# A change to a kernel

A Trainium2 kernel in raw Bass. Each change is traced through the code before it is run; then its result is given, and at the end why.

## The inputs

From the reference program:

~~~python
kernel_name = 'mk_recurrent_d1_jaxref_r8_b316b1'
~~~

The reference program's inputs, by name, type and shape:

~~~text
L0_attn_u: float32 [4, 256, 256]
L0_attn_W_in: float32 [1156, 256]
L0_attn_W_conv: float32 [640, 1, 4]
L0_attn_b_conv: float32 [640]
L0_attn_dt_bias: float32 [4]
L0_attn_A_log: float32 [4]
L0_attn_D: float32 [4]
L0_attn_norm_w: float32 [512]
L0_attn_W_out: float32 [256, 512]
L0_ffn_wg: float32 [256, 8]
L0_ffn_fc1_w: float32 [8, 256, 1024]
L0_ffn_fc1_b: float32 [8, 1024]
L0_ffn_fc2_w: float32 [8, 1024, 256]
L0_ffn_fc2_b: float32 [8, 256]
~~~

## The kernel

This version passes the check below. Parts that the changes do not touch are left out, as marked.

~~~python
from contextlib import ExitStack
import concourse.bass as bass
from concourse import mybir
F32 = mybir.dt.float32
BF16 = mybir.dt.bfloat16
I32 = mybir.dt.int32
U32 = mybir.dt.uint32
ALU = mybir.AluOpType
ACT = mybir.ActivationFunctionType
AX_X = mybir.AxisListType.X
P = 128
TAPS = 4
EPS = 1e-5
DROPPED = float(1 << 20)
def layer(nc, x, w_in_t, w_small, head_params, channel_params, w_out_t,
          fc1_w, fc1_b, fc2_w, fc2_b, out):
    TOKENS, DM = x.shape
    KD = DM // P
    TILES = TOKENS // P
    HEADS = head_params.shape[1] // 3
    DI = w_out_t.shape[0]
    HT = DI // P
    STATE = (w_in_t.shape[1] - 2 * DI - HEADS) // 2
    EXPERTS, _, HIDDEN = fc1_w.shape
    FT = HIDDEN // P
    CHOICES = 2
    CAP = CHOICES * TOKENS // EXPERTS
    SLOTS = EXPERTS * CAP
    CH = CAP // P
    REC = DM + 2
    SPAN = 512
    SPANS = TOKENS // SPAN
    TPS = SPAN // P
    SEQ = 256
    NSMALL = HEADS + EXPERTS
    CTILES = HT + 1
    assert HT == HEADS and STATE == 64 and CH == 2 and KD == 2
    slots_dram = nc.dram_tensor("expert_slots", [SLOTS, REC], F32).ap()
    moe_dram = nc.dram_tensor("moe_rows", [TOKENS, DM], F32).ap()
    with ExitStack() as ctx:
        def sb(name, shape, dt=F32):
            return ctx.enter_context(nc.sbuf_tensor(name, shape, dt))
        def sem(name):
            return ctx.enter_context(nc.semaphore(name))
        bank = [ctx.enter_context(nc.psum_tensor(f"bank{i}", [P, 512], F32)) for i in range(8)]
        x_sb = sb("x_sb", [P, TILES, DM])
        rec = sb("rec", [P, CHOICES, TILES, REC])
        xn_t = sb("xn_t", [P, KD, TOKENS])
        win = sb("win", [P, KD, w_in_t.shape[1]])
        wsmall = sb("wsmall", [P, KD, NSMALL])
        heads = sb("heads", [P, 3 * HEADS])
# ... lines 52 to 58 left out
        ident = sb("ident", [P, P])
        later = sb("later", [P, P])
        upto = sb("upto", [P, P])
        ones = sb("ones", [P, STATE])
        before16 = sb("before16", [P, P], BF16)
        ones16 = sb("ones16", [P, P], BF16)
        zeros = sb("zeros", [P, 4 * REC])
# ... lines 66 to 68 left out
        mv = sb("mv", [P, TILES, 2])
        std = sb("std", [P, TILES])
        rstd = sb("rstd", [P, TILES])
        shift = sb("shift", [P, TILES])
# ... lines 73 to 101 left out
        w1 = sb("w1", [P, 2, KD, HIDDEN])
        w2 = sb("w2", [P, 2, FT, DM])
        b1 = sb("b1", [P, 2, FT])
        b2 = sb("b2", [P, 2, DM])
        slots = sb("slots", [P, 2, CH, REC])
        slots_t = sb("slots_t", [P, 2, KD, CAP])
        hid = sb("hid", [P, FT, CAP])
        eo = sb("eo", [P, 2, CH, DM])
        gate = sb("gate", [P, 2, CH])
        row_t = sb("row_t", [P, CH])
        row_i = sb("row_i", [P, 2, CH], I32)
        moe = w1[:, :, :, :].rearrange("p u k f -> p u (k f)").rearrange("p u (t c) -> p u t c", c=DM)
        x_loaded = [sem(f"x_loaded{i}") for i in range(2)]
        small_loaded = sem("small_loaded")
        win_loaded = [sem(f"win_loaded{i}") for i in range(2)]
        wout_loaded = sem("wout_loaded")
        zeros_ready = sem("zeros_ready")
        dram_cleared = sem("dram_cleared")
        masks_ready = sem("masks_ready")
        pool_steps = sem("pool_steps")
# ... lines 122 to 125 left out
        std_ready = sem("std_ready")
        xn_ready = [sem(f"xn_ready{i}") for i in range(2)]
        shift_ready = sem("shift_ready")
        rec_copied = sem("rec_copied")
        xn_t_psum = sem("xn_t_psum")
        xn_t_ready = sem("xn_t_ready")
        small_psum = sem("small_psum")
        exp_in_ready = sem("exp_in_ready")
# ... lines 134 to 158 left out
        cb_ready = sem("cb_ready")
# ... lines 160 to 175 left out
        w_loaded = [[sem(f"w{j}_loaded{u}") for u in range(2)] for j in (1, 2)]
# ... lines 177 to 181 left out
        hid_ready = sem("hid_ready")
        fc2_psum = sem("fc2_psum")
# ... lines 184 to 198 left out
        w1_v = fc1_w.rearrange("e (k p) f -> e p k f", p=P)
        w2_v = fc2_w.rearrange("e (f p) d -> e p f d", p=P)
        HALF = TILES // 2
        STEPS = EXPERTS
# ... lines 203 to 205 left out
        def d_skip(h):
            return heads[:, 2 * HEADS + h:2 * HEADS + h + 1]
        def tap(c, j):
            return chan[:, c * TAPS + j:c * TAPS + j + 1]
        def conv_bias(c):
            return chan[:, CTILES * TAPS + c:CTILES * TAPS + c + 1]
        def norm_w(h):
            return chan[:, CTILES * TAPS + CTILES + h:CTILES * TAPS + CTILES + h + 1]
        Z = [("z", m, n) for n in range(SPANS) for m in range(HT)]
        X = [("xbc", m, n) for n in range(SPANS) for m in [HT] + list(range(HT))]
        PROJ = Z[0:5] + X[0:8] + Z[5:7] + X[8:10]+Z[7:]
        PROJ_BANKS = [0, 1, 4, 5, 6, 7]
        NPB = len(PROJ_BANKS)
        WARM_UP = 14
        DECAY_AT = 6
        PLACES_AT = 5
        XBC = [(i, m, n) for i, (kind, m, n) in enumerate(PROJ) if kind == "xbc"]
        TRANSPOSED, FC1_BANKS, FC2_BANKS, SEG, CB_THEN_Y, OUT_THEN_STATE = 0, [1, 2], [3, 4], 5, 6, 7
        NB1 = len(FC1_BANKS)
        def col0(kind, m):
            return m * P if kind == "z" else DI + m * P
        def convolved(c, n):
            return next(j for j, (_, m, nn) in enumerate(XBC) if (m, nn) == (c, n)) + 1
        block = ctx.enter_context(nc.Block())
        @block.sync
        def _(sp):
            for i in range(2):
                half = slice(i * HALF, (i + 1) * HALF)
                sp.dma_start(x_sb[:, half, :], x_v[:, half, :]).then_inc(x_loaded[i], 16)
            for n in range(2):
                c = slice(n * DI, DI if n == 0 else w_in_t.shape[1])
                sp.dma_start(win[:, :, c], win_v[:, :, c]).then_inc(win_loaded[n], 16)
            sp.wait_ge(zeros_ready, 1)
            for i in range(SLOTS // (4 * P)):
                dst = slots_dram[i * 4 * P:(i + 1) * 4 * P, :].rearrange("(p r) c -> p (r c)", p=P)
                sp.dma_start(dst, zeros[:, :]).then_inc(dram_cleared, 16)
            for i in range(TOKENS // (4 * P)):
                dst = moe_dram[i * 4 * P:(i + 1) * 4 * P, :].rearrange("(p r) c -> p (r c)", p=P)
                sp.dma_start(dst, zeros[:, 0:4 * DM]).then_inc(dram_cleared, 16)
            sp.dma_start(wout[:, :, :], w_out_t.rearrange("(h p) d -> p h d", p=P)).then_inc(wout_loaded, 16)
            def load_weights(e, u):
                sp.dma_start(w1[:, u, :, :], w1_v[e:e + 1].rearrange("e p k f -> (e p) k f")
                             ).then_inc(w_loaded[0][u], 16)
                sp.dma_start(w2[:, u, :, :], w2_v[e:e + 1].rearrange("e p f d -> (e p) f d")
                             ).then_inc(w_loaded[1][u], 16)
                sp.dma_start(b1[:, u, :], fc1_b[e:e + 1].rearrange("e p f -> (e p) f")
                             ).then_inc(bias_loaded[u], 16)
                sp.dma_start(b2[:, u, :], fc2_b[e:e + 1].to_broadcast([P, DM])
                             ).then_inc(bias_loaded[u], 16)
            def load_slots(e, u):
                sp.dma_start(slots[:, u, :, :], slots_v[e:e + 1].rearrange("e p h r -> (e p) h r")
                             ).then_inc(slots_loaded[u], 16)
            load_weights(0, 0)
            load_weights(1, 1)
            for s in scattered:
                sp.wait_ge(s, 16 * CHOICES * TILES // 4)
            load_slots(0, 0)
            load_slots(1, 1)
            for e in range(STEPS - 2):
                sp.wait_ge(slots_t_psum, e + 1)
                sp.wait_ge(slot_info, e + 1)
                load_slots(e + 2, e % 2)
                sp.wait_ge(fc2_psum, (e + 1) * CH)
                sp.wait_ge(fc2_read, CH + (e + 1) * CH)
                load_weights(e + 2, e % 2)
            for u in range(2):
# ... lines 272 to 282 left out
        def _(pool):
            done = [0]
            def step(ins):
                done[0] += 1
                return ins.then_inc(pool_steps, 1)
            nc.gpsimd.memset(zeros[:, :], 0.0).then_inc(zeros_ready, 1)
            step(nc.gpsimd.memset(ident[:, :], 0.0))
            step(nc.gpsimd.memset(later[:, :], 1.0))
            step(nc.gpsimd.memset(upto[:, :], 1.0))
            step(nc.gpsimd.memset(before16[:, :], 1.0))
            pool.wait_ge(pool_steps, 4)
            nc.gpsimd.affine_select(out=ident[:, :], in_=ident[:, :], compare_op=ALU.not_equal, fill=1.0,
                                    base=0, pattern=[[-1, P]], channel_multiplier=1).then_inc(masks_ready, 1)
            nc.gpsimd.affine_select(out=before16[:, :], in_=before16[:, :], compare_op=ALU.is_gt, fill=0.0,
                                    base=0, pattern=[[1, P]], channel_multiplier=-1).then_inc(masks_ready, 1)
            nc.gpsimd.memset(ones16[:, :], 1.0).then_inc(masks_ready, 1)
            nc.gpsimd.iota(prefer[:, :], pattern=[[-1, EXPERTS]], base=EXPERTS, channel_multiplier=0,
                           allow_small_or_imprecise_dtypes=True).then_inc(masks_ready, 1)
            nc.gpsimd.iota(slot0[:, :, :], pattern=[[0, CHOICES * TILES], [CAP, EXPERTS]], base=0,
                           channel_multiplier=0, allow_small_or_imprecise_dtypes=True).then_inc(masks_ready, 1)
            nc.gpsimd.affine_select(out=later[:, :], in_=later[:, :], compare_op=ALU.is_gt, fill=0.0,
                                    base=0, pattern=[[-1, P]], channel_multiplier=1).then_inc(masks_ready, 1)
            nc.gpsimd.affine_select(out=upto[:, :], in_=upto[:, :], compare_op=ALU.is_ge, fill=0.0,
                                    base=0, pattern=[[1, P]], channel_multiplier=-1).then_inc(masks_ready, 1)
            nc.gpsimd.memset(ones[:, :], 1.0).then_inc(masks_ready, 1)
            for k in range(CHOICES):
                nc.gpsimd.iota(rec[:, k, :, DM + 1], pattern=[[P, TILES]], base=1,
                               channel_multiplier=1, allow_small_or_imprecise_dtypes=True
                               ).then_inc(rec_copied, 1)
            for t in range(TILES):
                pool.wait_ge(xn_ready[t % 2], t // 2 + 1)
                nc.gpsimd.tensor_copy(rec[:, 1, t, 0:DM], rec[:, 0, t, 0:DM]).then_inc(rec_copied, 1)
            pool.wait_ge(rec_copied, CHOICES + TILES)
            pool.wait_ge(gates_ready, CHOICES)
            pool.wait_ge(slots_known, 1)
            pool.wait_ge(dram_cleared, 16 * (SLOTS + TOKENS) // (4 * P))
            for q in range(CHOICES * TILES):
                k, t = divmod(q, TILES)
                nc.gpsimd.indirect_dma_start(
                    out=slots_dram, out_offset=bass.IndirectOffsetOnAxis(ap=slot_i[:, q:q + 1].bitcast(U32), axis=0),
                    in_=rec[:, k, t, :], in_offset=None, bounds_check=SLOTS - 1, oob_is_err=False,
                ).then_inc(scattered[q % 4], 16)
            def stage(n):
                now = slice(n * P, (n + 1) * P)
                if n % TPS == 0:
                    pool.wait_ge(conv_read, (n // TPS + 1) * CTILES)
                if n >= 1:
                    pool.wait_ge(last_in_psum, n)
                nc.gpsimd.tensor_copy(x_chunk[:, :, :], xc[:, :, now]).then_inc(chunk_staged, 1)
                nc.gpsimd.tensor_copy(bc_chunk[:, :], bc[:, now]).then_inc(chunk_staged, 1)
                nc.gpsimd.tensor_tensor(
                    a_upto[:, :, :], a_dt[:, n, :].unsqueeze(2).to_broadcast([P, HEADS, P]),
                    upto[:, :].unsqueeze(1).to_broadcast([P, HEADS, P]), ALU.mult).then_inc(a_upto_ready, 1)
# ... lines 336 to 357 left out
        def _(act):
# ... lines 359 to 361 left out
            def act_transposed(t):
                act.wait_ge(xn_t_psum, t + 1)
                nc.scalar.copy(xn_t[:, :, t * P:(t + 1) * P],
                               bank[t % 2][:, 0:KD * P].rearrange("p (k c) -> p k c", k=KD)).then_inc(xn_t_ready, 1)
            for i in range(2):
                half = slice(i * HALF, (i + 1) * HALF)
                act.wait_ge(var_ready, i + 1)
                nc.scalar.activation(std[:, half], stat[:, 9, half], ACT.Sqrt).then_inc(std_ready, 1)
                act.wait_ge(shift_ready, i + 1)
                for t in range(i * HALF + 1, (i + 1) * HALF, 2):
                    nc.scalar.activation(rec[:, 0, t, 0:DM], x_sb[:, t, :], ACT.Identity, bias=shift[:, t:t + 1],
                                         scale=rstd[:, t:t + 1]).then_inc(xn_ready[1], 1)
                for t in range(i * HALF, (i + 1) * HALF):
                    act_transposed(t)
            act.wait_ge(small_loaded, 48)
            nc.scalar.activation(a_exp[:, :], a_log, ACT.Exp).then_inc(exp_out_ready, 1)
            act.wait_ge(exp_in_ready, 1)
            nc.scalar.activation(ex[:, :, :], lg[:, :, :], ACT.Exp).then_inc(exp_out_ready, 1)
            act.wait_ge(exp_in_ready, 2)
            nc.scalar.activation(dtw[:, 2, :, :], dtw[:, 1, :, :], ACT.Exp).then_inc(exp_out_ready, 1)
            def conv_silu(j):
                _, m, n = XBC[j]
                act.wait_ge(conv_ready, j + 1)
                dst = bc[:, n * SPAN:(n + 1) * SPAN] if m == HT else xc[:, m, n * SPAN:(n + 1) * SPAN]
                nc.scalar.activation(dst, conv[:, j % 4, :], ACT.Silu, bias=conv_bias(m)).then_inc(conv_read, 1)
                if m == HT:
                    act.wait_ge(conv_read, j + 1)
                    act.dma_start(c_low[:, n * SPAN:(n + 1) * SPAN], bc[STATE:2 * STATE, n * SPAN:(n + 1) * SPAN]
                                  ).then_inc(c_moved[n], 16)
            j = 0
            for i, (kind, m, n) in enumerate(PROJ):
                if i == PLACES_AT + 4:
                    act.wait_ge(decay_psum, 1)
                    nc.scalar.activation(decay[:, :, :], bank[2][:, 0:TILES * HEADS].rearrange("p (t h) -> p t h", h=HEADS),
                                         ACT.Exp).then_inc(decay_ready, 1)
# ... lines 397 to 407 left out
                    j += 1
            for j in range(len(XBC) - 4, len(XBC)):
                conv_silu(j)
            def act_step(n, pair, u, first=False):
                act.wait_ge(bias_loaded[u], (pair + 1) * 32)
                for f in range(FT):
                    act.wait_ge(fc1_psum, n * FT + f + 1)
                    nc.scalar.activation(hid[:, f, :], bank[FC1_BANKS[f % NB1]][:, 0:CAP], ACT.Gelu,
                                         bias=b1[:, u, f:f + 1]).then_inc(hid_ready, 1)
                    if f == 2 and not first:
                        act_square(n - 1)
                if not first:
                    act_store(n - 1)
                act.wait_ge(seg_psum, n + 1)
                nc.scalar.activation(mix[:, :, :], bank[SEG][:, :].rearrange("p (h l) -> p h l", h=HEADS),
                                     ACT.Exp).then_inc(seg_ready, 1)
                act.wait_ge(last_in_psum, n + 1)
                low = bank[OUT_THEN_STATE][0:STATE, :].rearrange("p (h l) -> p h l", h=HEADS)
                if u == 0:
                    nc.scalar.copy(b_tok[:, :], bank[OUT_THEN_STATE][:, 0:STATE]).then_inc(b_tok_ready, 1)
                    act.wait_ge(state_psum, pair + 1)
                    nc.scalar.copy(state[:, :, :], low).then_inc(state_ready, 1)
                else:
                    nc.scalar.activation(c_dec[:, :, :], low, ACT.Exp).then_inc(cexp_ready, 1)
            def act_square(n):
                act.wait_ge(g_ready, n + 1)
                nc.scalar.square(gsq[:, :, :], g[:, :, :]).then_inc(gsq_ready, 1)
            def act_store(n):
                act.wait_ge(s_psum, n + 1)
                nc.scalar.copy(s_out[:, bass.ds(n, 1), :].rearrange("p a c -> p (a c)"),
                               bank[OUT_THEN_STATE][:, 0:DM + 1]).then_inc(s_ready, 1)
            act_step(0, 0, 0, first=True)
            with act.Fori(0, STEPS // 2 - 1) as i:
                act_step(i * 2 + 1, i, 1)
                act_step(i * 2 + 2, i + 1, 0)
            act_step(STEPS - 1, STEPS // 2 - 1, 1)
            act_square(STEPS - 1)
            act_store(STEPS - 1)
            for i in range(4):
                t = slice(2 * i, 2 * i + 2)
                act.wait_ge(moe_loaded[i], 16)
                nc.scalar.activation(moe[:, 1, t, :], moe[:, 0, t, :], ACT.Silu).then_inc(moe_silu, 1)
        @block.vector
        def _(dve):
            chained = [0]
            def link(ins):
                chained[0] += 1
                ins.then_inc(dve_steps, 1)
                dve.wait_ge(dve_steps, chained[0])
            def step(ins):
                chained[0] += 1
                ins.then_inc(dve_steps, 1)
            V = nc.vector
            def stats(i):
                dve.wait_ge(x_loaded[i], 16)
                for t in range(i * HALF, (i + 1) * HALF):
                    step(V.bn_stats(bn[:, t, :], x_sb[:, t, :]))
                dve.wait_ge(dve_steps, chained[0])
                for t in range(i * HALF, (i + 1) * HALF):
                    step(V.bn_aggr(mv[:, t, :], bn[:, t, :]))
                dve.wait_ge(dve_steps, chained[0])
                half = slice(i * HALF, (i + 1) * HALF)
                V.tensor_scalar(stat[:, 9, half], mv[:, half, 1], EPS, None, ALU.add).then_inc(var_ready, 1)
            def normalise(i):
                half = slice(i * HALF, (i + 1) * HALF)
                dve.wait_ge(std_ready, i + 1)
                link(V.reciprocal(rstd[:, half], std[:, half]))
                V.scalar_tensor_tensor(shift[:, half], mv[:, half, 0], -1.0, rstd[:, half], ALU.mult, ALU.mult
                                       ).then_inc(shift_ready, 1)
                for t in range(i * HALF, (i + 1) * HALF, 2):
                    V.tensor_scalar(rec[:, 0, t, 0:DM], x_sb[:, t, :], mv[:, t, 0:1], rstd[:, t:t + 1],
                                    ALU.subtract, ALU.mult).then_inc(xn_ready[0], 1)
            stats(0)
            normalise(0)
            stats(1)
            normalise(1)
            def over_e(a):
                return a.unsqueeze(2).to_broadcast([P, a.shape[1], EXPERTS])
            small = bank[3][:, 0:TILES * NSMALL].rearrange("p (t c) -> p t c", c=NSMALL)
            logits = small[:, :, HEADS:NSMALL]
# ... lines 488 to 491 left out
            e_, d_, z_, z2, p_ = (dtw[:, n, :, :] for n in (2, 3, 4, 5, 6))
            dve.wait_ge(small_psum, 1)
            dve.wait_ge(small_loaded, 48)
            dve.wait_ge(masks_ready, 8)
            r_count, d_count = [0], [0]
            def r(ins):
                r_count[0] += 1
                ins.then_inc(router_steps, 1)
            def d(ins):
                d_count[0] += 1
                ins.then_inc(dt_steps, 1)
            def after_r():
                dve.wait_ge(router_steps, r_count[0])
            def after_d():
                dve.wait_ge(dt_steps, d_count[0])
# ... lines 507 to 580 left out
            after_r()
            for k in range(CHOICES):
                V.tensor_tensor(rec[:, k, :, DM], top[k], stat[:, 7, :], ALU.mult).then_inc(gates_ready, 1)
            dve.wait_ge(place_psum, 1)
            places = bank[2][:, 0:P].rearrange("p (q e) -> p q e", e=EXPERTS)
            link(V.tensor_scalar(place[:, 0, :, :], places, float(CAP), DROPPED, ALU.is_ge, ALU.mult))
            link(V.tensor_tensor(place[:, 1, :, :], places, place[:, 0, :, :], ALU.add))
# ... lines 588 to 590 left out
            V.tensor_copy(slot_i[:, :], slot_f[:, :]).then_inc(slots_known, 1)
            def dve_slots(e, pair, u):
                dve.wait_ge(slots_t_psum, e + 1)
                V.tensor_copy(slots_t[:, u, :, :], bank[TRANSPOSED][:, :].rearrange("p (k s) -> p k s", k=KD)
                              ).then_inc(slots_t_ready, 1)
                dve.wait_ge(slots_loaded[u], (pair + 1) * 16)
                dve.wait_ge(eo_free, e + 1)
                V.tensor_copy(gate[:, u, :], slots[:, u, :, DM])
                V.tensor_scalar(row_t[:, :], slots[:, u, :, DM + 1], 0.0, DROPPED, ALU.is_equal, ALU.mult
                                ).then_inc(row_step, 1)
                dve.wait_ge(row_step, e + 1)
                V.scalar_tensor_tensor(row_i[:, u, :], slots[:, u, :, DM + 1], -1.0, row_t[:, :],
                                       ALU.add, ALU.add).then_inc(slot_info, 1)
# ... lines 604 to 623 left out
            def dve_step(n, pair, u, first=False, last=False):
# ... lines 625 to 628 left out
                def per_step(a):
                    return a[:, bass.ds(n, 1), :].rearrange("p a h -> p (a h)").unsqueeze(2).to_broadcast([P, HEADS, P])
# ... lines 631 to 643 left out
                                    c_low[:, now].unsqueeze(1).to_broadcast([STATE, HEADS, P]), ALU.mult
                                    ).then_inc(cdec_ready, 1)
                if not last:
                    dve_slots(n + 1, pair + u, 1 - u)
                for h in range(CH):
                    if last and h == CH - 1:
                        dve_gated(n, now)
                    dve.wait_ge(fc2_psum, n * CH + h + 1)
                    V.tensor_tensor(eo[:, u, h, :], bank[FC2_BANKS[h]][:, 0:DM], b2[:, u, :], ALU.add
                                    ).then_inc(fc2_read, 1)
# ... lines 654 to 658 left out
            def dve_gated(n, now):
                dve.wait_ge(y_psum, n + 1)
                for h in range(HT):
                    V.scalar_tensor_tensor(g[:, h, :], xc[:, h, now], d_skip(h), bank[CB_THEN_Y][:, h * P:(h + 1) * P],
                                           ALU.mult, ALU.add).then_inc(y_read, 1)
                dve.wait_ge(y_read, n * HT + HT)
                V.tensor_tensor(g[:, :, :], g[:, :, :], zs[:, :, now], ALU.mult).then_inc(g_ready, 1)
            def sum_squares(n):
                dve.wait_ge(gsq_ready, n + 1)
                V.tensor_reduce(gsum[:, :], gsq[:, :, :].rearrange("p h l -> p l h"), AX_X, ALU.add
                                ).then_inc(gsum_ready, 1)
# ... lines 670 to 699 left out
        def _(pe):
            T = nc.tensor
            pe.wait_ge(zeros_ready, 1)
            for _ in range(WARM_UP):
                T.matmul(bank[7][:, 0:P], zeros[:, 0:P], zeros[:, 0:P], start=True, stop=True)
            pe.wait_ge(masks_ready, 8)
            pe.wait_ge(small_loaded, 48)
            def small_products(t):
                pe.wait_ge(xn_t_ready, t + 1)
                for k in range(KD):
                    last = T.matmul(bank[3][:, t * NSMALL:(t + 1) * NSMALL], xn_t[:, k, t * P:(t + 1) * P],
                                    wsmall[:, k, :], start=(k == 0), stop=(k == KD - 1))
                return last
            for t in range(TILES):
                pe.wait_ge(xn_ready[t % 2], t // 2 + 1)
                if t >= 2:
                    pe.wait_ge(xn_t_ready, t - 1)
                for k in range(KD):
                    last = T.transpose(bank[t % 2][:, k * P:(k + 1) * P], rec[:, 0, t, k * P:(k + 1) * P], ident[:, :])
                last.then_inc(xn_t_psum, 1)
                if t >= 2:
                    small_products(t - 2)
            small_products(TILES - 2)
            small_products(TILES - 1).then_inc(small_psum, 1)
            def place_products():
                pe.wait_ge(hot_ready, 1)
                q = CHOICES * TILES
                rows = hot[:, :, :]
                T.matmul(bank[2][:, 0:q * EXPERTS], before16[:, :], rows.rearrange("p q e -> p (q e)"),
                         start=True, stop=False)
                for n in range(q - 1):
                    dst = bank[2][:, (n + 1) * EXPERTS:q * EXPERTS].rearrange("p (q e) -> p q e", e=EXPERTS)
                    last = T.matmul(dst, ones16[:, :],
                                    hot[:, n, :].unsqueeze(1).to_broadcast([P, q - 1 - n, EXPERTS]),
                                    start=False, stop=(n == q - 2))
                last.then_inc(place_psum, 1)
            def slots_transposed(e, pair, u):
                pe.wait_ge(slots_loaded[u], (pair + 1) * 16)
                for k in range(KD):
                    for h in range(CH):
                        last = T.transpose(bank[TRANSPOSED][:, k * CAP + h * P:k * CAP + (h + 1) * P],
                                           slots[:, u, h, k * P:(k + 1) * P], ident[:, :])
                last.then_inc(slots_t_psum, 1)
            def projected_read(i):
                kind, m, n = PROJ[i]
                if kind == "z":
                    pe.wait_ge(z_ready, Z.index((kind, m, n)) + 1)
                else:
                    pe.wait_ge(conv_ready, convolved(m, n))
            for i, (kind, m, n) in enumerate(PROJ):
                pe.wait_ge(win_loaded[0 if kind == "z" else 1], 16)
                if i == PLACES_AT:
                    place_products()
                if i == PLACES_AT + 4:
                    pe.wait_ge(a_dt_ready, 1)
# ... lines 755 to 762 left out
                for k in range(KD):
                    last = T.matmul(bank[PROJ_BANKS[i % NPB]][:, :], win[:, k, c:c + P], xn_t[:, k, n * SPAN:(n + 1) * SPAN],
                                    start=(k == 0), stop=(k == KD - 1))
                last.then_inc(proj_psum, 1)
            def fc1(n, pair, u, tiles=range(FT)):
                pe.wait_ge(slots_t_ready, n + 1)
                pe.wait_ge(w_loaded[0][u], (pair + 1) * 16)
                for f in tiles:
                    pe.wait_ge(hid_ready, n * FT + f + 1)
                    for k in range(KD):
                        last = T.matmul(bank[FC1_BANKS[f % NB1]][:, 0:CAP], w1[:, u, k, f * P:(f + 1) * P],
                                        slots_t[:, u, k, :], start=(k == 0), stop=(k == KD - 1))
                    last.then_inc(fc1_psum, 1)
            def fc2(n, u, h):
                pe.wait_ge(fc2_read, n * CH + h + 1)
                for f in range(FT):
                    if h == 0:
                        pe.wait_ge(hid_ready, n * FT + NB1 + f + 1)
                    last = T.matmul(bank[FC2_BANKS[h]][:, 0:DM], hid[:, f, h * P:(h + 1) * P], w2[:, u, f, :],
                                    start=(f == 0), stop=(f == FT - 1))
                last.then_inc(fc2_psum, 1)
            def out_proj(n):
                dst = bank[OUT_THEN_STATE]
                pe.wait_ge(g_ready, n + 1)
                for h in range(HT):
                    T.matmul(dst[:, 0:DM], g[:, h, :], wout[:, h, :], start=(h == 0), stop=(h == HT - 1))
                pe.wait_ge(gsum_ready, n + 1)
                T.matmul(dst[:, DM:DM + 1], gsum[:, :], ones[:, 0:1], start=True, stop=True).then_inc(s_psum, 1)
            def chunk_inputs(n, pair, u, first):
# ... lines 792 to 808 left out
                if u == 0:
                    T.transpose(bank[OUT_THEN_STATE][:, 0:P], bc_chunk[:, :], ident[:, :]).then_inc(last_in_psum, 1)
                else:
                    T.matmul(bank[OUT_THEN_STATE][0:STATE, :], ones[:, :], steps,
                             start=True, stop=True).then_inc(last_in_psum, 1)
            def chunk_state(pair):
                pe.wait_ge(xd_ready, pair + 1)
                pe.wait_ge(b_tok_ready, pair + 1)
                T.matmul(bank[OUT_THEN_STATE][0:STATE, :], b_tok[:, :], xd[:, :, :].rearrange("p h l -> p (h l)"),
                         start=True, stop=True).then_inc(state_psum, 1)
            def chunk_y(n, pair, u):
                pe.wait_ge(xs_ready, n + 1)
                pe.wait_ge(mix_ready, n + 1)
                if u == 1:
                    pe.wait_ge(state_ready, pair + 1)
                    pe.wait_ge(cdec_ready, pair + 1)
                for h in range(HEADS):
                    dst = bank[CB_THEN_Y][:, h * P:(h + 1) * P]
                    last = T.matmul(dst, xs[:, h, :], mix[:, h, :], start=True, stop=(u == 0))
                    if u == 1:
                        last = T.matmul(dst, state[:, h, :], c_dec[:, h, :], start=False, stop=True)
                last.then_inc(y_psum, 1)
            def pe_step(n, pair, u, first=False, last=False):
# ... lines 832 to 844 left out
                if u == 0:
                    pe.wait_ge(xd_ready, pair + 1)
                if not last:
                    slots_transposed(n + 1, pair + u, 1 - u)
                pe.wait_ge(w_loaded[1][u], (pair + 1) * 16)
                fc2(n, u, 0)
                if u == 0:
                    chunk_state(pair)
                if last:
                    chunk_y(n, pair, u)
                fc2(n, u, 1)
                if u == 1:
                    pe.wait_ge(cexp_ready, pair + 1)
                if not last:
                    chunk_y(n, pair, u)
            for i in range(2):
                projected_read(len(PROJ) - NPB + i)
            pe.wait_ge(decay_ready, 1)
# ... lines 863 to 871 left out
def kernel(**inputs):
# ... lines 873 to 898 left out
    args = [nc.dram_tensor(k, v.shape, mybir.dt.from_np(v.dtype), kind="ExternalInput").ap() for k, v in arrays.items()]
    args.append(nc.dram_tensor("out", arrays["x"].shape, F32, kind="ExternalOutput").ap())
# ... lines 901 to 904 left out
~~~

## The check

Each version is built for the chip and then run in the instruction-level simulator with its race detector on. The run must end, and the outputs must be finite and agree with the reference within bounds. A version can fail by a data race, a semaphore race, a deadlock, NaN or inf, wrong values, a read of memory that it has not written, or a refusal by the build. The simulator fills memory that was never written with NaN and refuses most reads of bytes that still belong to an earlier tile.

## Change 1, to the kernel above

~~~diff
--- before.py
+++ after.py
@@ -5,12 +5,15 @@
 BF16 = mybir.dt.bfloat16
 I32 = mybir.dt.int32
 U32 = mybir.dt.uint32
+F16 = mybir.dt.float16
 ALU = mybir.AluOpType
 ACT = mybir.ActivationFunctionType
 AX_X = mybir.AxisListType.X
 P = 128
 TAPS = 4
 EPS = 1e-5
+XN_SCALE = 1024.0
+EXP1 = float(1 << 23)
 DROPPED = float(1 << 20)
 def layer(nc, x, w_in_t, w_small, head_params, channel_params, w_out_t,
           fc1_w, fc1_b, fc2_w, fc2_b, out):
@@ -28,6 +31,7 @@
     SLOTS = EXPERTS * CAP
     CH = CAP // P
     REC = DM + 2
+    PARTS = 2
     SPAN = 512
     SPANS = TOKENS // SPAN
     TPS = SPAN // P
@@ -45,6 +49,7 @@
         bank = [ctx.enter_context(nc.psum_tensor(f"bank{i}", [P, 512], F32)) for i in range(8)]
         x_sb = sb("x_sb", [P, TILES, DM])
         rec = sb("rec", [P, CHOICES, TILES, REC])
+        ident16 = sb("ident16", [P, P], F16)
         xn_t = sb("xn_t", [P, KD, TOKENS])
         win = sb("win", [P, KD, w_in_t.shape[1]])
         wsmall = sb("wsmall", [P, KD, NSMALL])
@@ -59,7 +64,7 @@
         ident = sb("ident", [P, P])
         later = sb("later", [P, P])
         upto = sb("upto", [P, P])
-        ones = sb("ones", [P, STATE])
+        ones = sb("ones", [P, P])
         before16 = sb("before16", [P, P], BF16)
         ones16 = sb("ones16", [P, P], BF16)
         zeros = sb("zeros", [P, 4 * REC])
@@ -104,13 +109,19 @@
         b1 = sb("b1", [P, 2, FT])
         b2 = sb("b2", [P, 2, DM])
         slots = sb("slots", [P, 2, CH, REC])
-        slots_t = sb("slots_t", [P, 2, KD, CAP])
+        slots_t = sb("slots_t", [P, 2, PARTS, KD, CAP], F16)
         hid = sb("hid", [P, FT, CAP])
+        w1s = sb("w1s", [P, 2, PARTS, KD, HIDDEN], F16)
+        squares = sb("squares", [P, 2])
+        scales = sb("scales", [P, 2, 3])
         eo = sb("eo", [P, 2, CH, DM])
         gate = sb("gate", [P, 2, CH])
         row_t = sb("row_t", [P, CH])
         row_i = sb("row_i", [P, 2, CH], I32)
         moe = w1[:, :, :, :].rearrange("p u k f -> p u (k f)").rearrange("p u (t c) -> p u t c", c=DM)
+        xn = hid[:, :, :].rearrange("p f s -> p (f s)").rearrange("p (t c) -> p t c", c=DM)
+        halves = [[rec[:, 0, t, 0:DM].bitcast(F16)[:, part * DM:(part + 1) * DM] for part in range(PARTS)]
+                  for t in range(TILES)]
         x_loaded = [sem(f"x_loaded{i}") for i in range(2)]
         small_loaded = sem("small_loaded")
         win_loaded = [sem(f"win_loaded{i}") for i in range(2)]
@@ -126,7 +137,16 @@
         std_ready = sem("std_ready")
         xn_ready = [sem(f"xn_ready{i}") for i in range(2)]
         shift_ready = sem("shift_ready")
+        rec_numbered = sem("rec_numbered")
+        high_ready = sem("high_ready")
+        low_ready = sem("low_ready")
         rec_copied = sem("rec_copied")
+        squares_ready = sem("squares_ready")
+        squares_psum = sem("squares_psum")
+        exponent_ready = sem("exponent_ready")
+        scale_ready = sem("scale_ready")
+        w1_high = sem("w1_high")
+        w1_split = sem("w1_split")
         xn_t_psum = sem("xn_t_psum")
         xn_t_ready = sem("xn_t_ready")
         small_psum = sem("small_psum")
@@ -222,6 +242,7 @@
         XBC = [(i, m, n) for i, (kind, m, n) in enumerate(PROJ) if kind == "xbc"]
         TRANSPOSED, FC1_BANKS, FC2_BANKS, SEG, CB_THEN_Y, OUT_THEN_STATE = 0, [1, 2], [3, 4], 5, 6, 7
         NB1 = len(FC1_BANKS)
+        PRODUCTS = [(0, 0), (0, 1), (1, 0)]
         def col0(kind, m):
             return m * P if kind == "z" else DI + m * P
         def convolved(c, n):
@@ -235,6 +256,10 @@
             for n in range(2):
                 c = slice(n * DI, DI if n == 0 else w_in_t.shape[1])
                 sp.dma_start(win[:, :, c], win_v[:, :, c]).then_inc(win_loaded[n], 16)
+            def load_w1(e, u):
+                sp.dma_start(w1[:, u, :, :], w1_v[e:e + 1].rearrange("e p k f -> (e p) k f")
+                             ).then_inc(w_loaded[0][u], 16)
+            load_w1(0, 0)
             sp.wait_ge(zeros_ready, 1)
             for i in range(SLOTS // (4 * P)):
                 dst = slots_dram[i * 4 * P:(i + 1) * 4 * P, :].rearrange("(p r) c -> p (r c)", p=P)
@@ -244,8 +269,6 @@
                 sp.dma_start(dst, zeros[:, 0:4 * DM]).then_inc(dram_cleared, 16)
             sp.dma_start(wout[:, :, :], w_out_t.rearrange("(h p) d -> p h d", p=P)).then_inc(wout_loaded, 16)
             def load_weights(e, u):
-                sp.dma_start(w1[:, u, :, :], w1_v[e:e + 1].rearrange("e p k f -> (e p) k f")
-                             ).then_inc(w_loaded[0][u], 16)
                 sp.dma_start(w2[:, u, :, :], w2_v[e:e + 1].rearrange("e p f d -> (e p) f d")
                              ).then_inc(w_loaded[1][u], 16)
                 sp.dma_start(b1[:, u, :], fc1_b[e:e + 1].rearrange("e p f -> (e p) f")
@@ -255,6 +278,10 @@
             def load_slots(e, u):
                 sp.dma_start(slots[:, u, :, :], slots_v[e:e + 1].rearrange("e p h r -> (e p) h r")
                              ).then_inc(slots_loaded[u], 16)
+            load_w1(1, 1)
+            for _ in range(1):
+                sp.wait_ge(low_ready, TILES)
+                sp.dma_start(rec[:, 1, :, 0:DM], rec[:, 0, :, 0:DM]).then_inc(rec_copied, 16)
             load_weights(0, 0)
             load_weights(1, 1)
             for s in scattered:
@@ -262,6 +289,8 @@
             load_slots(0, 0)
             load_slots(1, 1)
             for e in range(STEPS - 2):
+                sp.wait_ge(w1_split, e + 1)
+                load_w1(e + 2, e % 2)
                 sp.wait_ge(slots_t_psum, e + 1)
                 sp.wait_ge(slot_info, e + 1)
                 load_slots(e + 2, e % 2)
@@ -287,11 +316,14 @@
                 return ins.then_inc(pool_steps, 1)
             nc.gpsimd.memset(zeros[:, :], 0.0).then_inc(zeros_ready, 1)
             step(nc.gpsimd.memset(ident[:, :], 0.0))
+            step(nc.gpsimd.memset(ident16[:, :], 0.0))
             step(nc.gpsimd.memset(later[:, :], 1.0))
             step(nc.gpsimd.memset(upto[:, :], 1.0))
             step(nc.gpsimd.memset(before16[:, :], 1.0))
-            pool.wait_ge(pool_steps, 4)
+            pool.wait_ge(pool_steps, 5)
             nc.gpsimd.affine_select(out=ident[:, :], in_=ident[:, :], compare_op=ALU.not_equal, fill=1.0,
+                                    base=0, pattern=[[-1, P]], channel_multiplier=1).then_inc(masks_ready, 1)
+            nc.gpsimd.affine_select(out=ident16[:, :], in_=ident16[:, :], compare_op=ALU.not_equal, fill=1.0,
                                     base=0, pattern=[[-1, P]], channel_multiplier=1).then_inc(masks_ready, 1)
             nc.gpsimd.affine_select(out=before16[:, :], in_=before16[:, :], compare_op=ALU.is_gt, fill=0.0,
                                     base=0, pattern=[[1, P]], channel_multiplier=-1).then_inc(masks_ready, 1)
@@ -308,16 +340,19 @@
             for k in range(CHOICES):
                 nc.gpsimd.iota(rec[:, k, :, DM + 1], pattern=[[P, TILES]], base=1,
                                channel_multiplier=1, allow_small_or_imprecise_dtypes=True
-                               ).then_inc(rec_copied, 1)
+                               ).then_inc(rec_numbered, 1)
             for t in range(TILES):
                 pool.wait_ge(xn_ready[t % 2], t // 2 + 1)
-                nc.gpsimd.tensor_copy(rec[:, 1, t, 0:DM], rec[:, 0, t, 0:DM]).then_inc(rec_copied, 1)
-            pool.wait_ge(rec_copied, CHOICES + TILES)
+                nc.gpsimd.tensor_scalar(halves[t][0], xn[:, t, :], XN_SCALE, None, ALU.mult).then_inc(high_ready, 1)
+            pool.wait_ge(rec_numbered, CHOICES)
+            pool.wait_ge(low_ready, TILES)
             pool.wait_ge(gates_ready, CHOICES)
             pool.wait_ge(slots_known, 1)
             pool.wait_ge(dram_cleared, 16 * (SLOTS + TOKENS) // (4 * P))
             for q in range(CHOICES * TILES):
                 k, t = divmod(q, TILES)
+                if q == TILES:
+                    pool.wait_ge(rec_copied, 16)
                 nc.gpsimd.indirect_dma_start(
                     out=slots_dram, out_offset=bass.IndirectOffsetOnAxis(ap=slot_i[:, q:q + 1].bitcast(U32), axis=0),
                     in_=rec[:, k, t, :], in_offset=None, bounds_check=SLOTS - 1, oob_is_err=False,
@@ -369,7 +404,7 @@
                 nc.scalar.activation(std[:, half], stat[:, 9, half], ACT.Sqrt).then_inc(std_ready, 1)
                 act.wait_ge(shift_ready, i + 1)
                 for t in range(i * HALF + 1, (i + 1) * HALF, 2):
-                    nc.scalar.activation(rec[:, 0, t, 0:DM], x_sb[:, t, :], ACT.Identity, bias=shift[:, t:t + 1],
+                    nc.scalar.activation(xn[:, t, :], x_sb[:, t, :], ACT.Identity, bias=shift[:, t:t + 1],
                                          scale=rstd[:, t:t + 1]).then_inc(xn_ready[1], 1)
                 for t in range(i * HALF, (i + 1) * HALF):
                     act_transposed(t)
@@ -379,6 +414,17 @@
             nc.scalar.activation(ex[:, :, :], lg[:, :, :], ACT.Exp).then_inc(exp_out_ready, 1)
             act.wait_ge(exp_in_ready, 2)
             nc.scalar.activation(dtw[:, 2, :, :], dtw[:, 1, :, :], ACT.Exp).then_inc(exp_out_ready, 1)
+            def act_squares(e, pair, u, first=False):
+                act.wait_ge(w_loaded[0][u], (pair + 1) * 16)
+                if not first:
+                    act.wait_ge(squares_psum, e)
+                nc.scalar.activation(w1s[:, u, 0, :, :], w1[:, u, :, :], ACT.Square, accum_out=squares[:, 0:1]
+                                     ).then_inc(squares_ready, 1)
+            def act_high(e, u):
+                act.wait_ge(scale_ready, e * 2 + 2)
+                act.wait_ge(squares_ready, e + 1)
+                nc.scalar.activation(w1s[:, u, 0, :, :], w1[:, u, :, :], ACT.Copy, scale=scales[:, u, 1:2]
+                                     ).then_inc(w1_high, 1)
             def conv_silu(j):
                 _, m, n = XBC[j]
                 act.wait_ge(conv_ready, j + 1)
@@ -388,8 +434,11 @@
                     act.wait_ge(conv_read, j + 1)
                     act.dma_start(c_low[:, n * SPAN:(n + 1) * SPAN], bc[STATE:2 * STATE, n * SPAN:(n + 1) * SPAN]
                                   ).then_inc(c_moved[n], 16)
+            act_squares(0, 0, 0, first=True)
             j = 0
             for i, (kind, m, n) in enumerate(PROJ):
+                if i == 2:
+                    act_high(0, 0)
                 if i == PLACES_AT + 4:
                     act.wait_ge(decay_psum, 1)
                     nc.scalar.activation(decay[:, :, :], bank[2][:, 0:TILES * HEADS].rearrange("p (t h) -> p t h", h=HEADS),
@@ -408,14 +457,16 @@
                     j += 1
             for j in range(len(XBC) - 4, len(XBC)):
                 conv_silu(j)
-            def act_step(n, pair, u, first=False):
+            def act_step(n, pair, u, first=False, last=False):
                 act.wait_ge(bias_loaded[u], (pair + 1) * 32)
                 for f in range(FT):
                     act.wait_ge(fc1_psum, n * FT + f + 1)
                     nc.scalar.activation(hid[:, f, :], bank[FC1_BANKS[f % NB1]][:, 0:CAP], ACT.Gelu,
-                                         bias=b1[:, u, f:f + 1]).then_inc(hid_ready, 1)
+                                         bias=b1[:, u, f:f + 1], scale=scales[:, u, 2:3]).then_inc(hid_ready, 1)
                     if f == 2 and not first:
                         act_square(n - 1)
+                if not last:
+                    act_squares(n + 1, pair + u, 1 - u)
                 if not first:
                     act_store(n - 1)
                 act.wait_ge(seg_psum, n + 1)
@@ -425,10 +476,13 @@
                 low = bank[OUT_THEN_STATE][0:STATE, :].rearrange("p (h l) -> p h l", h=HEADS)
                 if u == 0:
                     nc.scalar.copy(b_tok[:, :], bank[OUT_THEN_STATE][:, 0:STATE]).then_inc(b_tok_ready, 1)
+                    act_high(n + 1, 1 - u)
                     act.wait_ge(state_psum, pair + 1)
                     nc.scalar.copy(state[:, :, :], low).then_inc(state_ready, 1)
                 else:
                     nc.scalar.activation(c_dec[:, :, :], low, ACT.Exp).then_inc(cexp_ready, 1)
+                    if not last:
+                        act_high(n + 1, 1 - u)
             def act_square(n):
                 act.wait_ge(g_ready, n + 1)
                 nc.scalar.square(gsq[:, :, :], g[:, :, :]).then_inc(gsq_ready, 1)
@@ -440,7 +494,7 @@
             with act.Fori(0, STEPS // 2 - 1) as i:
                 act_step(i * 2 + 1, i, 1)
                 act_step(i * 2 + 2, i + 1, 0)
-            act_step(STEPS - 1, STEPS // 2 - 1, 1)
+            act_step(STEPS - 1, STEPS // 2 - 1, 1, last=True)
             act_square(STEPS - 1)
             act_store(STEPS - 1)
             for i in range(4):
@@ -475,12 +529,33 @@
                 V.scalar_tensor_tensor(shift[:, half], mv[:, half, 0], -1.0, rstd[:, half], ALU.mult, ALU.mult
                                        ).then_inc(shift_ready, 1)
                 for t in range(i * HALF, (i + 1) * HALF, 2):
-                    V.tensor_scalar(rec[:, 0, t, 0:DM], x_sb[:, t, :], mv[:, t, 0:1], rstd[:, t:t + 1],
+                    V.tensor_scalar(xn[:, t, :], x_sb[:, t, :], mv[:, t, 0:1], rstd[:, t:t + 1],
                                     ALU.subtract, ALU.mult).then_inc(xn_ready[0], 1)
+            def low_parts(tiles):
+                for t in tiles:
+                    dve.wait_ge(high_ready, t + 1)
+                    V.scalar_tensor_tensor(halves[t][1], xn[:, t, :], XN_SCALE, halves[t][0], ALU.mult, ALU.subtract
+                                           ).then_inc(low_ready, 1)
+            def dve_scale(e, u):
+                dve.wait_ge(squares_psum, e + 1)
+                V.tensor_scalar(scales[:, u, 0:1].bitcast(U32), bank[FC2_BANKS[0]][:, DM:DM + 1].bitcast(U32), 24, None,
+                                ALU.logical_shift_right).then_inc(exponent_ready, 1)
+                dve.wait_ge(exponent_ready, e + 1)
+                j = scales[:, u, 0:1].bitcast(I32)
+                V.tensor_scalar(scales[:, u, 1:2].bitcast(I32), j, -EXP1, float(127 + 77) * EXP1, ALU.mult, ALU.add
+                                ).then_inc(scale_ready, 1)
+                V.tensor_scalar(scales[:, u, 2:3].bitcast(I32), j, EXP1, float(127 - 77 - 10) * EXP1, ALU.mult, ALU.add
+                                ).then_inc(scale_ready, 1)
+            def dve_low(e, u):
+                dve.wait_ge(scale_ready, e * 2 + 2)
+                dve.wait_ge(w1_high, e + 1)
+                V.scalar_tensor_tensor(w1s[:, u, 1, :, :], w1[:, u, :, :], scales[:, u, 1:2], w1s[:, u, 0, :, :],
+                                       ALU.mult, ALU.subtract).then_inc(w1_split, 1)
             stats(0)
             normalise(0)
             stats(1)
             normalise(1)
+            low_parts(range(HALF))
             def over_e(a):
                 return a.unsqueeze(2).to_broadcast([P, a.shape[1], EXPERTS])
             small = bank[3][:, 0:TILES * NSMALL].rearrange("p (t c) -> p t c", c=NSMALL)
@@ -492,7 +567,7 @@
             e_, d_, z_, z2, p_ = (dtw[:, n, :, :] for n in (2, 3, 4, 5, 6))
             dve.wait_ge(small_psum, 1)
             dve.wait_ge(small_loaded, 48)
-            dve.wait_ge(masks_ready, 8)
+            dve.wait_ge(masks_ready, 9)
             r_count, d_count = [0], [0]
             def r(ins):
                 r_count[0] += 1
@@ -581,6 +656,9 @@
             after_r()
             for k in range(CHOICES):
                 V.tensor_tensor(rec[:, k, :, DM], top[k], stat[:, 7, :], ALU.mult).then_inc(gates_ready, 1)
+            low_parts(range(HALF, TILES))
+            dve_scale(0, 0)
+            dve_low(0, 0)
             dve.wait_ge(place_psum, 1)
             places = bank[2][:, 0:P].rearrange("p (q e) -> p q e", e=EXPERTS)
             link(V.tensor_scalar(place[:, 0, :, :], places, float(CAP), DROPPED, ALU.is_ge, ALU.mult))
@@ -591,7 +669,7 @@
             V.tensor_copy(slot_i[:, :], slot_f[:, :]).then_inc(slots_known, 1)
             def dve_slots(e, pair, u):
                 dve.wait_ge(slots_t_psum, e + 1)
-                V.tensor_copy(slots_t[:, u, :, :], bank[TRANSPOSED][:, :].rearrange("p (k s) -> p k s", k=KD)
+                V.tensor_copy(slots_t[:, u, :, :, :].rearrange("p a k s -> p (a k s)"), bank[TRANSPOSED][:, :].bitcast(F16)
                               ).then_inc(slots_t_ready, 1)
                 dve.wait_ge(slots_loaded[u], (pair + 1) * 16)
                 dve.wait_ge(eo_free, e + 1)
@@ -644,7 +722,9 @@
                                     c_low[:, now].unsqueeze(1).to_broadcast([STATE, HEADS, P]), ALU.mult
                                     ).then_inc(cdec_ready, 1)
                 if not last:
+                    dve_scale(n + 1, 1 - u)
                     dve_slots(n + 1, pair + u, 1 - u)
+                    dve_low(n + 1, 1 - u)
                 for h in range(CH):
                     if last and h == CH - 1:
                         dve_gated(n, now)
@@ -702,7 +782,7 @@
             pe.wait_ge(zeros_ready, 1)
             for _ in range(WARM_UP):
                 T.matmul(bank[7][:, 0:P], zeros[:, 0:P], zeros[:, 0:P], start=True, stop=True)
-            pe.wait_ge(masks_ready, 8)
+            pe.wait_ge(masks_ready, 9)
             pe.wait_ge(small_loaded, 48)
             def small_products(t):
                 pe.wait_ge(xn_t_ready, t + 1)
@@ -715,7 +795,7 @@
                 if t >= 2:
                     pe.wait_ge(xn_t_ready, t - 1)
                 for k in range(KD):
-                    last = T.transpose(bank[t % 2][:, k * P:(k + 1) * P], rec[:, 0, t, k * P:(k + 1) * P], ident[:, :])
+                    last = T.transpose(bank[t % 2][:, k * P:(k + 1) * P], xn[:, t, k * P:(k + 1) * P], ident[:, :])
                 last.then_inc(xn_t_psum, 1)
                 if t >= 2:
                     small_products(t - 2)
@@ -735,11 +815,16 @@
                 last.then_inc(place_psum, 1)
             def slots_transposed(e, pair, u):
                 pe.wait_ge(slots_loaded[u], (pair + 1) * 16)
-                for k in range(KD):
-                    for h in range(CH):
-                        last = T.transpose(bank[TRANSPOSED][:, k * CAP + h * P:k * CAP + (h + 1) * P],
-                                           slots[:, u, h, k * P:(k + 1) * P], ident[:, :])
+                for h in range(CH):
+                    rows = slots[:, u, h, 0:DM].bitcast(F16)
+                    for k in range(PARTS * KD):
+                        last = T.transpose(bank[TRANSPOSED][:, :].bitcast(F16)[:, k * CAP + h * P:k * CAP + (h + 1) * P],
+                                           rows[:, k * P:(k + 1) * P], ident16[:, :])
                 last.then_inc(slots_t_psum, 1)
+            def weight_squares(e):
+                pe.wait_ge(squares_ready, e + 1)
+                T.matmul(bank[FC2_BANKS[0]][:, DM:DM + 1], ones[:, :], squares[:, 0:1],
+                         start=True, stop=True).then_inc(squares_psum, 1)
             def projected_read(i):
                 kind, m, n = PROJ[i]
                 if kind == "z":
@@ -748,6 +833,8 @@
                     pe.wait_ge(conv_ready, convolved(m, n))
             for i, (kind, m, n) in enumerate(PROJ):
                 pe.wait_ge(win_loaded[0 if kind == "z" else 1], 16)
+                if i == 2:
+                    weight_squares(0)
                 if i == PLACES_AT:
                     place_products()
                 if i == PLACES_AT + 4:
@@ -766,12 +853,14 @@
                 last.then_inc(proj_psum, 1)
             def fc1(n, pair, u, tiles=range(FT)):
                 pe.wait_ge(slots_t_ready, n + 1)
-                pe.wait_ge(w_loaded[0][u], (pair + 1) * 16)
+                pe.wait_ge(w1_split, n + 1)
                 for f in tiles:
                     pe.wait_ge(hid_ready, n * FT + f + 1)
                     for k in range(KD):
-                        last = T.matmul(bank[FC1_BANKS[f % NB1]][:, 0:CAP], w1[:, u, k, f * P:(f + 1) * P],
-                                        slots_t[:, u, k, :], start=(k == 0), stop=(k == KD - 1))
+                        for a, b in PRODUCTS:
+                            last = T.matmul(bank[FC1_BANKS[f % NB1]][:, 0:CAP], w1s[:, u, a, k, f * P:(f + 1) * P],
+                                            slots_t[:, u, b, k, :], start=(k == 0 and (a, b) == PRODUCTS[0]),
+                                            stop=(k == KD - 1 and (a, b) == PRODUCTS[-1]))
                     last.then_inc(fc1_psum, 1)
             def fc2(n, u, h):
                 pe.wait_ge(fc2_read, n * CH + h + 1)
@@ -809,7 +898,7 @@
                 if u == 0:
                     T.transpose(bank[OUT_THEN_STATE][:, 0:P], bc_chunk[:, :], ident[:, :]).then_inc(last_in_psum, 1)
                 else:
-                    T.matmul(bank[OUT_THEN_STATE][0:STATE, :], ones[:, :], steps,
+                    T.matmul(bank[OUT_THEN_STATE][0:STATE, :], ones[:, 0:STATE], steps,
                              start=True, stop=True).then_inc(last_in_psum, 1)
             def chunk_state(pair):
                 pe.wait_ge(xd_ready, pair + 1)
@@ -845,6 +934,7 @@
                 if u == 0:
                     pe.wait_ge(xd_ready, pair + 1)
                 if not last:
+                    weight_squares(n + 1)
                     slots_transposed(n + 1, pair + u, 1 - u)
                 pe.wait_ge(w_loaded[1][u], (pair + 1) * 16)
                 fc2(n, u, 0)
~~~

### Trace

1. The hunks in order.
- Constants `F16`, `XN_SCALE`, `EXP1`, `PARTS = 2`, `PRODUCTS`.
- New tiles `ident16`, `w1s`, `squares`, `scales`; `ones` widens to `[P, P]`; `slots_t` becomes fp16; `xn` aliases `hid`; `halves` aliases `rec[:, 0, t, 0:DM]`.
- Nine new semaphores.
- SP: `load_w1` split off, gated by `w1_split`; a DMA copies `rec[:, 0]` to `rec[:, 1]` on `rec_copied`.
- Pool: `ident16` mask, high halves, new waits.
- ACT: `xn` output, `act_squares`, `act_high`, Gelu `scale`.
- DVE: `xn` output, `low_parts`, `dve_scale`, `dve_low`, fp16 copy of bank 0.
- PE: `masks_ready` 9, fp16 transposes, `weight_squares` into bank 3, three-product `fc1`.

2. Sizes. `KD == 2` gives DM 256, `CH == 2` gives CAP 256. The closing loop reads `moe[:, 0, t, :]` over 8 tiles, which suggests TILES 8, HIDDEN 1024, FT 8, EXPERTS 8. Then `hid` holds 8 × 256 = 2048 floats, exactly `xn` as 8 × 256. `w1s` adds 2·2·2·1024·2 B = 16 KiB per partition. The total cannot be formed, as most allocations are left out.

3. Mask counts. Pool now has five `step` memsets and waits for 5. `masks_ready` gets ident, ident16, before16, ones16, prefer, slot0, later, upto, ones: 9, matching both waits. `weight_squares` reads `ones` after PE's `wait_ge(masks_ready, 9)`.

4. `xn` against `hid`. Can Gelu overwrite `xn` before its readers finish? The readers are PE's transposes, Pool's `tensor_scalar` and `low_parts`. Gelu waits `fc1_psum`, which needs `slots_t_ready`, `slots_loaded`, `scattered`, and the scatter follows `pool.wait_ge(low_ready, TILES)`. Each low part waits `high_ready`. For odd t, DVE's read of ACT's `xn` is ordered through `xn_ready[1]` then `high_ready`. That wait on `low_ready` closes it.

5. The `rec` copy. SP waits `low_ready` 8 and writes `rec[:, 1, :, 0:DM]`. Columns DM and DM+1 are separate bytes. Pool waits `rec_copied` 16 at q = 8, the first k = 1 scatter; the iotas moved to `rec_numbered`, so 16 comes from the DMA alone. Scatters 0 to 7 only read `rec[:, 0]`, as the copy does.

6. Prologue cycle? ACT `act_squares(0)` needs only `w_loaded[0][0]`. PE at i = 2 waits `squares_ready` 1. ACT at i = 2 waits `scale_ready` 2. DVE reaches `dve_scale(0, 0)` after the router, whose printed ACT inputs (`exp_out_ready`) precede `act_squares`. It then waits `w1_high` 1, and only afterwards `place_psum`. PE's i = 2 follows at most projections 0 and 1, which ACT handles before stopping. The router body is left out; the printed waits form no cycle.

7. Bank 3 in the prologue. `FC2_BANKS[0]` is 3, the bank of `small`, columns 0 to TILES·NSMALL = 8 × 12 = 96. `weight_squares(0)` writes column 256 on all 128 partitions. The Trainium skill, "PSUM — Partial Sum Buffer", says two engines collide on one bank and quadrant even at disjoint columns. So is the write ordered after DVE's reads of `small`? PE waits `squares_ready` 1. ACT issues that Square after `act.wait_ge(exp_in_ready, 2)`, which DVE raises once `lg` and `dtw[:, 1]` exist. Reads of `small` before those increments are ordered. Whether a later router instruction reads `logits` from PSUM lies in the left-out lines 507 to 580, so the point stays open.

8. Bank 3 in the loop. `weight_squares(n + 1)` waits `squares_ready` n+2. Step 1 writes column 256 while DVE's read `bank[3][:, 0:DM]` for step 0 must be over. PE passed `pe.wait_ge(fc2_read, n * CH + h + 1)` in `fc2(0, 0, 1)`, value 2, but SP's `CH + (e + 1) * CH` implies a start value of CH, so this wait covers nothing of step 0. A longer chain does: `act_squares(2)` follows `act_square(0)`, which waits `g_ready` 1. For a step that is not last, `dve_gated` is called in left-out lines, apparently after the `eo` loop, and `g_ready` follows `dve.wait_ge(y_read, ...)`. The call's position is not printed.

9. Then `fc2(n, u, 0)` writes bank 3 while `dve_scale(n + 1)` reads column 256. The printed waits in `fc2` are `fc2_read` and `hid_ready`, and `pe_step` waits `w_loaded[1][u]` before it. At n = 0, h = 0: `fc2_read >= 1`, met by the start value. At n = 1: `fc2_read >= 3`, the read of bank 3 in step 0. `hid_ready >= n*8 + 3 + f` is raised by Gelus that precede `act_squares(n + 1)`. None follows `exponent_ready` or `scale_ready` of expert n+1. `slots_transposed` waits only `slots_loaded`, which SP gates on step n−1 events. So after `squares_psum` reaches n+2, DVE reads bank 3 and PE runs eight transposes, then eight matmuls into bank 3, with no semaphore from DVE to PE. The bytes differ: columns 0–255 against 256, and `start=True` clears bits, not data, so values survive. The bank and quadrants are the same, which is an unordered bank conflict on every non-last step. The left-out part of `pe_step` precedes `weight_squares` and cannot follow this read.

10. `w1s` and `w1`. `act_squares(n + 1)` overwrites `w1s[:, 1-u, 0]`, last read by `fc1(n − 1)`; ACT has waited `fc1_psum` up to step n. `act_high` waits `squares_ready` e+1 for the write after write. `load_w1(e + 2)` waits `w1_split` e+1, after `dve_low(e)`, which follows `act_high(e)`. For n = 1, `act_squares(2, 1, 0)` waits 32 on `w_loaded[0][0]`: loads 0 and 2. For n = 6, expert 7, pair 3 waits 64: loads 1, 3, 5, 7. The counts agree.

11. `scales`. `scales[:, 1-u, 2:3]` was read by the Gelus of step n−1; the rewrite follows `squares_psum`, after `act_squares(n + 1)`, behind a further step of Gelus. Gelu's read is ordered by `scale_ready`, `w1_split`, `fc1_psum`. `exponent_ready` gets one increment per expert, `scale_ready` two, matching e+1 and 2e+2.

12. Operands and values. The skill's PSUM page says a transpose writes its input dtype uncast, in aligned pairs; offsets k·256 + h·128 are even and reach 1024 fp16, one bank. The shift by 24 yields j = E/2 for biased exponent E. The scale exponent is 204 − j, so the scale is 2^(77−j) and ‖w‖ is about 2^(j−63.5): scaled weights stay below about 2^14.5. The inverse exponent 40 + j gives 2^(j−87), cancelling 2^(77−j) and 1024. Multiples of 2^23 below 2^31 are exact in fp32. |xn|·1024 is at most 16384, inside fp16. Zeroed slots give zero halves. Whether the builder accepts mixed fp32/fp16 operands and `accum_out` with fp16 output, the Trainium skill does not say.

13. Weighing. Counts, aliases and arithmetic close. Steps 7 and 8 rest on unprinted lines. Step 9 is shown by printed lines: the DVE read of `bank[FC2_BANKS[0]][:, DM:DM + 1]` and the matmuls of `fc2(0, 0, 0)` into the same bank have no ordering, first in step 0. The reservation is that the bytes are disjoint and eight transposes separate the accesses in time, so a detector working by address or by actual overlap would stay silent. The forecast is a PSUM bank conflict on bank 3.

Verdict before the run: it fails with a data race (chance of passing: 42 in 100).

### Result

The version failed with a data race.

~~~text
PsumBankConflict: PSUM bank conflict (core 0): DVE READ(bank3) and the earlier PE WRITE(bank3) both use PSUM bank 3, partitions 0-31, and nothing orders them: the earlier instruction is PE instruction #180 and engine DVE is only synchronized with PE instructions through #164.
Prior Instruction I-1530 :  PE Matmult wait:S[hid_ready]>=10 out=[dt.float32@bank3_set:[[512, 128], [1, 256]]] in=[dt.float32@w2_set+1792:[[4096, 128], [1, 256]], dt.float32@hid_set+1792:[[2048, 128], [1, 128]]] start_tensor_calc=False stop_tensor_calc=True tile_size=(128, 128) tile_position=(0, 0)  update:S[fc2_psum]++1
Current Instruction I-936 : DVE TensorScalarPtr wait:S[squares_psum]>=2 out=[dt.uint32@scales_set+3:[[6, 128], [1, 1]]] in=[dt.uint32@bank3_set+256:[[512, 128], [1, 1]], 24] op0=AluOpType.logical_shift_right reverse0=False op1=AluOpType.bypass reverse1=False apply_transpose=False is_tensor_scalar_addr=False is_scalar_tensor_tensor=False is_tensor_tensor_scan=False negate_second_output=False  update:S[exponent_ready]++1
~~~

## Trying a fix

Step 9 found this fault. DVE's `squares_psum` >= 2 read of bank 3 column 256 is synchronized through PE #164; eight transposes and eight matmuls reach #180, `fc2(0, 0, 0)` at f = 7. PE must wait for `exponent_ready` n + 2 before `fc2(n, u, 0)`.

~~~diff
--- before.py
+++ after.py
@@ -937,4 +937,5 @@
                     weight_squares(n + 1)
                     slots_transposed(n + 1, pair + u, 1 - u)
+                    pe.wait_ge(exponent_ready, n + 2)
                 pe.wait_ge(w_loaded[1][u], (pair + 1) * 16)
                 fc2(n, u, 0)
~~~

Expert n + 1 raises `exponent_ready` to n + 2 when the bank read completes, so the matmuls follow it. The next increment needs a later `weight_squares`, behind this wait. DVE needs `squares_psum` n + 2, already issued; a cycle would need an unprinted DVE wait on later PE work, which is unlikely. The remaining risk is a second fault hidden in later steps, such as the ordering left open in step 8. Passing is more likely than not. Chance of passing: 77 in 100.

The patched version passed the check.

The pass confirms that ordering the first `fc2` half behind the read ends the reported conflict and that no cycle or second fault shows in the simulator; the patched version was not run on a chip. The patch cures the fault. It keeps the whole change and gives up the overlap of those matmuls with the read and with DVE work queued before it. The same wait could stand inside `fc2`, for `h == 0` on non-last steps.

## Why change 1 failed

The rule, from the message and the Trainium skill, "PSUM — Partial Sum Buffer": two engines must be ordered per bank and quadrant, even on disjoint columns. On a chip, an overlap in time raises an error and can corrupt the read (not run).

Before the change, the printed loop reader of this bank was DVE's addition into `eo`. It raises `fc2_read`, for which `fc2` waits before writing the bank again.

The trace in hindsight. Step 9 decided it and named the reported pair. One slip there: "SP gates on step n−1 events". The gates `w1_split`, `slots_t_psum` and `slot_info` at n belong to expert n−1, handled in step n−2; the finding stands.

Steps 6, 7 and 8 rested on left-out lines. The patched version ran to the end with the sum still in bank 3 and no deadlock or conflict reported, which settles all three for the simulator, though not which left-out line orders the accesses. The build accepted step 12's operands. Step 13's reservation fell: the detector goes by bank and ordering.

To carry over. When a change parks a small result in spare columns of a PSUM bank already in use, check that the bank's next matmul is ordered after the new read and the new write after the previous read, by a direct wait or a chain of waits; disjoint columns in one bank and quadrant give no protection.
